# A change to a kernel

A Trainium2 kernel in raw Bass. Each change is traced through the code before it is run; then its result is given, and at the end why.

## The inputs

The reference program's inputs, by name, type and shape:

~~~text
x: float32 [8, 128, 128]
ctx_768: float32 [8, 128, 96]
mask_BxS_bf1: bool [8, 128]
mask_BxS2_bf1: bool [8, 128]
mask_BxS2_bk0: bool [8, 128]
L0_attn_Wq: float32 [128, 1024]
L0_attn_Wk: float32 [128, 1024]
L0_attn_Wv: float32 [128, 1024]
L0_attn_Wo: float32 [1024, 128]
L0_xattn_Wq: float32 [128, 512]
L0_xattn_Wk: float32 [96, 512]
L0_xattn_Wv: float32 [96, 512]
L0_xattn_Wout: float32 [512, 128]
L0_xattn_bout: float32 [128]
L0_ffn_router_w: float32 [8, 128]
L0_ffn_w1: float32 [8, 128, 512]
L0_ffn_b1: float32 [8, 512]
L0_ffn_w2: float32 [8, 512, 128]
L0_ffn_b2: float32 [8, 128]
L1_attn_Wq: float32 [16, 128, 64]
L1_attn_Wk: float32 [16, 128, 64]
L1_attn_Wv: float32 [16, 128, 64]
L1_attn_proj_w: float32 [128, 1024]
L1_attn_proj_b: float32 [128]
L1_xattn_Wq: float32 [128, 128]
L1_xattn_Wk: float32 [96, 128]
L1_xattn_Wv: float32 [96, 128]
L1_xattn_W_film_in: float32 [128, 256]
L1_xattn_b_film_in: float32 [256]
L1_xattn_W_film_out: float32 [128, 256]
L1_xattn_b_film_out: float32 [256]
L1_xattn_g_norm_in: float32 [128]
L1_xattn_b_norm_in: float32 [128]
L1_xattn_g_norm_out: float32 [128]
L1_xattn_b_norm_out: float32 [128]
L1_xattn_g_ffn: float32 [128]
L1_xattn_b_ffn: float32 [128]
L1_xattn_W1: float32 [128, 512]
L1_xattn_b1: float32 [512]
L1_xattn_W2: float32 [512, 128]
L1_xattn_b2: float32 [128]
L1_xattn_log_dt: float32 [128]
L1_xattn_A_re: float32 [128, 64]
L1_xattn_A_im: float32 [128, 64]
L1_xattn_C_re: float32 [128, 64]
L1_xattn_C_im: float32 [128, 64]
L1_xattn_D_skip: float32 [128]
L1_xattn_mod_gate: float32 []
L1_ffn_wqkv: float32 [2, 128, 1536]
L1_ffn_q_scale: float32 [2, 64]
L1_ffn_k_scale: float32 [2, 64]
L1_ffn_wo: float32 [2, 512, 128]
L1_ffn_ln_g: float32 [2, 128]
L1_ffn_ln_b: float32 [2, 128]
L1_ffn_w1: float32 [2, 128, 682]
L1_ffn_b1: float32 [2, 682]
L1_ffn_w2: float32 [2, 341, 128]
L1_ffn_b2: float32 [2, 128]
L2_attn_Wq: float32 [128, 128]
L2_attn_bq: float32 [128]
L2_attn_Wk: float32 [128, 128]
L2_attn_bk: float32 [128]
L2_attn_Wv: float32 [128, 128]
L2_attn_bv: float32 [128]
L2_attn_Wo: float32 [128, 128]
L2_attn_bo: float32 [128]
L2_attn_rel_k_emb: float32 [257, 8]
L2_attn_rel_v_emb: float32 [257, 8]
L2_xattn_Wq: float32 [128, 128]
L2_xattn_Wk: float32 [96, 128]
L2_xattn_Wv: float32 [96, 128]
L2_xattn_Wo: float32 [128, 128]
L2_ffn_gate_w: float32 [128, 8]
L2_ffn_w1: float32 [8, 128, 512]
L2_ffn_w2: float32 [8, 512, 128]
L3_attn_Wq_down: float32 [128, 1024]
L3_attn_Wk_down: float32 [128, 1024]
L3_attn_Wv_down: float32 [128, 1024]
L3_attn_Wq_up_c: float32 [64, 4]
L3_attn_Wq_up_e: float32 [64, 4]
L3_attn_Wk_up_c: float32 [64, 4]
L3_attn_Wk_up_e: float32 [64, 4]
L3_attn_Wv_up: float32 [64, 8]
L3_attn_Wc: float32 [128, 128]
L3_xattn_ln_x_g: float32 [96]
L3_xattn_ln_x_b: float32 [96]
L3_xattn_ln_l_g: float32 [128]
L3_xattn_ln_l_b: float32 [128]
L3_xattn_qn_g: float32 [64]
L3_xattn_kn_g: float32 [64]
L3_xattn_Wq: float32 [128, 128]
L3_xattn_Wkv: float32 [256, 96]
L3_xattn_Wlkv: float32 [256, 128]
L3_xattn_Wo: float32 [128, 128]
L3_xattn_bo: float32 [128]
L3_ffn_w_g: float32 [128, 8]
L3_ffn_c_fc: float32 [8, 128, 512]
L3_ffn_c_proj: float32 [8, 512, 128]
~~~

## The kernel

This version passes the check below. Parts that the changes do not touch are left out, as marked.

~~~python
import itertools
from contextlib import ExitStack
import numpy as np
import concourse.bass as bass
from concourse import mybir
LAYERS = (0, 1, 2, 3, 4, 5, 6, 7, 8, 9, 10, 11)
ALU = mybir.AluOpType
ACT = mybir.ActivationFunctionType
F32 = mybir.dt.float32
BF16 = mybir.dt.bfloat16
AX_X = mybir.AxisListType.X
ds = bass.ds
P = 128
# ... lines 14 to 47 left out
class Core:
# ... lines 49 to 67 left out
    def take_masks(self, dve):
        dve.wait_ge(self.inputs_loaded, 64)
        self.nc.vector.tensor_copy(self.text_on[:, :], self.text_bytes[:, :])
        self.nc.vector.tensor_scalar(self.key_bias[:, :], self.mask_bytes[:, 0:B * P], 1.0, FAR, ALU.subtract, ALU.mult)
# ... lines 72 to 77 stand in the diff
        m = Marks(self.ln_sem[engine], names, self.ln_passed[engine])
        self.ln_passed[engine] += len(m.names)
# ... lines 80 to 93 left out
def for_heads(bias, n=4):
    return bias.unsqueeze(1).broadcast_to([bias.shape[0], n, bias.shape[1]])
def layer_l0_xattn(core, tag, w):
    nc, ps, norm = core.nc, core.ps, NormInBlock(core)
    H, K = 8, 64
    CH = H * K // P
    S_BANKS, T_BANKS, F_BANKS, O_BANKS = (0, 1), (2, 3), (4, 5), (6, 7)
# ... lines 101 to 112 left out
        core.count(n) for n in (
            "ones_set", "x_out", "x_biased", "bank_filled", "bank_emptied", "attn_scores", "attn_tops", "attn_shifted",
            "attn_turned", "attn_exped", "attn_valued", "attn_inverse", "attn_normed", "attn_added"))
# ... lines 116 to 126 left out
    with nc.Block(tag, no_gpsimd_drain=True) as block:
        @block.gpsimd
        def _(pool):
# ... lines 130 to 133 left out
            for h in range(2):
                pool.wait_ge(norm.xn.sem, norm.batch(norm.xn, B // 2 * (h + 1) - 1))
                xs = core.x[:, B // 2 * h:B // 2 * (h + 1), :]
                nc.gpsimd.tensor_tensor(xs, xs, bo.unsqueeze(1).broadcast_to([P, B // 2, D]), ALU.add) \
# ... lines 138 to 140 left out
        def _(pe):
# ... lines 142 to 163 left out
            for fill in first:
                if fill == ("v", 0):
                    norm.pe(pe, 0, O_BANKS[0])
# ... lines 167 to 169 left out
            norm.pe(pe, 1, O_BANKS[1])
            for n in TURNS:
                if 0 <= n < B:
                    for par in range(2):
# ... lines 174 to 176 left out
                        for i in range(CH):
                            t = nc.tensor.transpose(ps[T_BANKS[par]][:, i * P:(i + 1) * P],
                                                    shift[:, par, i * P:(i + 1) * P], core.ident[:, :])
# ... lines 180 to 221 left out
        def _(act):
# ... lines 223 to 237 left out
            for fill in first:
                if fill == ("q", 0, 0):
                    act.wait_ge(norm.turned.sem, norm.half(norm.turned, 0))
                    nc.scalar.copy(core.xnT[:, half(0)], ps[O_BANKS[0]][:, :]).then_inc(x_out.sem, x_out.up())
# ... lines 242 to 253 left out
        def _(dve):
# ... lines 255 to 257 left out
            nc.vector.tensor_copy(core.xnT[:, half(1)], ps[O_BANKS[1]][:, :]).then_inc(x_out.sem, x_out.up())
# ... lines 259 to 296 left out
class NormInBlock:
    EVENTS = ("stats", "aggr", "eps", "rstd", "xn", "turned")
    def __init__(self, core, src=None, out=None, earlier=None):
        self.core, self.nc = core, core.nc
# ... lines 301 to 310 left out
        nc, core, half = self.nc, self.core, B // 2
# ... lines 312 to 321 left out
        core, half = self.core, B // 2
# ... lines 323 to 333 left out
        core, half = self.core, B // 2
# ... lines 335 to 338 left out
    def pe(self, pe, h, bank):
        for b in range(B // 2 * h, B // 2 * (h + 1)):
            pe.wait_ge(self.xn.sem, self.batch(self.xn, b))
            t = self.nc.tensor.transpose(self.core.ps[bank][:, b % 4 * P:(b % 4 + 1) * P], self.out[:, b, :],
                                         self.core.ident[:, :])
        t.then_inc(self.turned.sem, self.turned.up())
class SmallHeads:
# ... lines 346 to 348 left out
    def __init__(self, core, c, wo, more=None, o=None):
        self.core, self.nc, self.wo = core, core.nc, wo
# ... lines 351 to 382 left out
    def pe_masks(self, pe, p, bias):
        for n in (2 * p, 2 * p + 1):
            on, mask = bias(p // 2, n % 4)
            self.nc.tensor.matmul(self.by_head(self.core.ps[n % 4][:, :]), on, mask, start=True, stop=False)
    def pe_turn(self, pe, p):
        for n in (2 * p, 2 * p + 1):
# ... lines 389 to 391 left out
            for i in range(4):
                t = self.nc.tensor.transpose(self.core.ps[4 + n % 2][:, i * P:(i + 1) * P],
                                             self.shift[:, n % 4, i * P:(i + 1) * P], self.core.ident[:, :])
# ... lines 395 to 407 left out
    def pe_back(self, pe, b, bank):
        for j in range(4):
            t = self.nc.tensor.transpose(self.core.ps[bank][:, j * P:(j + 1) * P],
                                         self.oT[:, j * P:(j + 1) * P], self.core.ident[:, :])
        t.then_inc(self.back.sem, self.back.up())
    def pe_turn_out(self, pe, b, bank):
        self.nc.tensor.transpose(self.core.ps[bank][:, 0:P], self.o_of(b).rearrange("p h d -> p (h d)"),
                                 self.core.ident[:, :]).then_inc(self.turned_out.sem, self.turned_out.up())
    def pe_project(self, pe, b, bank):
# ... lines 417 to 424 stand in the diff
                pe.wait_ge(self.normed.sem, self.normed.at((p - 4) // 2))
                self.pe_turn_out(pe, (p - 4) // 2, 7)
            if p + 2 < self.STEPS:
                before_scores(p + 2)
                self.pe_free(pe, p + 2)
                self.pe_masks(pe, p + 2, bias)
                self.pe_products(pe, p + 2, False, True)
            if p % 2 and 0 <= (p - 3) // 2 < B:
                b = (p - 3) // 2
                pe.wait_ge(self.outs.sem, self.outs.at(b))
                if b > 0:
                    pe.wait_ge(self.added.sem, self.added.at(b - 1))
                self.pe_back(pe, b, 7)
            if 1 <= p <= self.STEPS:
                self.pe_values(pe, p - 1)
            if p % 2 == 0 and 0 <= (p - 4) // 2 < B:
                self.pe_project(pe, (p - 4) // 2, 7)
# ... lines 442 to 446 left out
    def dve_shift(self, dve, p):
        for n in (2 * p, 2 * p + 1):
            dve.wait_ge(self.tops.sem, self.tops.at(n))
            self.nc.vector.tensor_tensor(self.by_head(self.shift[:, n % 4, :]), self.by_head(self.core.ps[n % 4][:, :]),
                                         self.top[:, n % 4, :].unsqueeze(2).broadcast_to([P, 4, P]), ALU.add) \
                .then_inc(self.shifted.sem, self.shifted.up())
    def dve_norm(self, dve, b, bank):
# ... lines 454 to 457 left out
        self.nc.vector.tensor_tensor(self.o_of(b), o[:, :, 0:8],
                                     self.inv[:, b % 2, :].unsqueeze(2).broadcast_to([P, 16, 8]), ALU.mult) \
# ... lines 460 to 496 left out
def layer_l2_xattn(core, tag, w):
    nc, ps, norm = core.nc, core.ps, NormInBlock(core)
# ... lines 499 to 503 left out
        core.count(n) for n in ("ones_set", "keys_made", "values_made", "keys_out", "keys_read",
                                                "keys_out1", "values_out", "x_out", "queries_made", "queries_out"))
    half = lambda h: slice(h * BANK, h * BANK + BANK)
    made = lambda bank: ps[bank][:, :].rearrange("p (b h d) -> p b h d", b=4, h=16)
    with nc.Block(tag, no_gpsimd_drain=True) as block:
# ... lines 509 to 518 left out
        def _(pe):
# ... lines 520 to 534 left out
            def before_scores(p):
# ... lines 536 to 539 left out
                    pe.wait_ge(values_out.sem, values_out.at(1))
                if p == 8:
                    pe.wait_ge(keys_out1.sem, keys_out1.at(3))
# ... lines 543 to 549 stand in the diff
            act.wait_ge(*core.w_loaded[tag])
            act.wait_ge(keys_made.sem, keys_made.at(0))
            for i in range(4):
# ... lines 553 to 576 left out
def layer_l3_attn(core, tag, w):
    nc, ps, norm = core.nc, core.ps, NormInBlock(core)
# ... lines 579 to 586 left out
    (ones_set, eff_made, eff_out, x_out, made, rotated, k_summed, q_summed, keys_out, values_made, values_out) = (
        core.count(n) for n in ("ones_set", "eff_made", "eff_out", "x_out", "made", "rotated",
                                                "k_summed", "q_summed", "keys_out", "values_made", "values_out"))
    half = lambda h: slice(h * BANK, h * BANK + BANK)
    ORDER = (("k", eff_k[:, 0, :]), ("ks", eff_k[:, 1, :]), ("q", eff_q[:, 0, :]), ("qs", eff_q[:, 1, :]))
    with nc.Block(tag, no_gpsimd_drain=True) as block:
# ... lines 593 to 605 left out
        def _(pe):
# ... lines 607 to 633 left out
            def before_scores(p):
# ... lines 635 to 637 left out
                    pe.wait_ge(rotated.sem, rotated.at(3))
                if p in (0, 8):
# ... lines 640 to 646 stand in the diff
            act.wait_ge(*core.w_loaded[tag])
            for n, eff in enumerate((eff_q, eff_k)):
# ... lines 649 to 668 left out
        def _(dve):
# ... lines 670 to 673 left out
            def rotate(h):
                for n, (name, table) in enumerate((("k", cos), ("ks", sin), ("q", cos), ("qs", sin))):
                    dve.wait_ge(made.sem, made.at(4 * h + n))
                    nc.vector.tensor_tensor(rope[name][:, half(h)].rearrange("p (b t) -> p b t", t=P),
                                            ps[4 * h + n][:, :].rearrange("p (b t) -> p b t", t=P),
                                            table.unsqueeze(1).broadcast_to([P, 4, P]), ALU.mult) \
# ... lines 680 to 696 left out
        self.core, self.nc, self.tag = core, core.nc, tag
# ... lines 698 to 700 left out
        self.picks, self.before = [c.take(B, 8) for _ in range(2)], [c.take(B, 8) for _ in range(2)]
# ... lines 702 to 708 left out
    def pe(self, pe):
        for b in range(B):
            mm = self.nc.tensor.matmul(self.scores()[:, b * 8:(b + 1) * 8], self.core.xnT[:, b * P:(b + 1) * P], self.wr,
                                       start=True, stop=True)
        mm.then_inc(self.scored.sem, self.scored.up())
# ... lines 714 to 825 left out
def mixture(core, tag, c, w1, w2, act_func, route, aside=None):
    nc, ps, x, norm = core.nc, core.ps, core.x, NormInBlock(core)
# ... lines 828 to 830 left out
    UP_BANKS, Y_BANKS = (0, 1, 2, 3), (4, 5, 6)
# ... lines 832 to 837 left out
    with nc.Block(tag, no_gpsimd_drain=True) as block:
# ... lines 839 to 855 left out
        def _(pe):
            def up(u):
# ... lines 858 to 860 left out
                for i in range(HC):
                    if u > 0:
                        pe.wait_ge(up_out.sem, up_out.at((u - 1) * HC + i))
                    nc.tensor.matmul(ps[UP_BANKS[i]][:, :], wa[e % 2][:, i * P:(i + 1) * P], core.xnT[:, half(h)],
                                     start=True, stop=True).then_inc(up_made.sem, up_made.up())
            def down(u):
# ... lines 867 to 870 left out
                for t in range(4):
                    for i in range(HC):
# ... lines 873 to 878 stand in the diff
            pe.wait_ge(x_out.sem, x_out.at(1))
            route.pe(pe)
            for u in range(UNITS + 1):
                if u < UNITS:
                    up(u)
                if u == COUNTS_AT:
# ... lines 885 to 890 stand in the diff
            act.wait_ge(norm.turned.sem, norm.half(norm.turned, 0))
            nc.scalar.copy(core.xnT[:, half(0)], ps[Y_BANKS[0]][:, :]).then_inc(x_out.sem, x_out.up())
            route.act(act)
            core.load_table(act_func)
            for u in range(UNITS):
                if u >= 2:
                    act.wait_ge(down_made.sem, down_made.at(u - 2))
                for i in range(HC):
                    act.wait_ge(up_made.sem, up_made.at(u * HC + i))
                    nc.scalar.activation(hT[u % 2][:, i, :], ps[UP_BANKS[i]][:, :], act_func) \
# ... lines 901 to 927 left out
def over_experts(col):
    return col.unsqueeze(2).broadcast_to([P, B, 8])
# ... lines 930 to 955 left out
def layer_l3_ffn(core, tag, w, w1, w2):
    nc, ps, x, norm = core.nc, core.ps, core.x, NormInBlock(core)
# ... lines 958 to 965 left out
    UP_BANKS, Y_BANKS = (0, 1, 2, 3), (4, 5, 6)
# ... lines 967 to 970 left out
    made, back = [c.take(3, D) for _ in range(FIRST, LAST)], c.take(2 * B, D)
# ... lines 972 to 982 left out
    with nc.Block(tag, no_gpsimd_drain=True) as block:
# ... lines 984 to 1030 left out
        def _(pe):
            def up(j):
# ... lines 1033 to 1035 left out
                for i in range(HC):
                    if j > 0:
                        pe.wait_ge(up_out.sem, up_out.at((j - 1) * HC + i))
                    nc.tensor.matmul(ps[UP_BANKS[i]][:, 0:N(j)], wa[:, e, i * P:(i + 1) * P], tokens,
# ... lines 1040 to 1051 left out
            def turn(g):
# ... lines 1053 to 1057 left out
                else:
                    pe.wait_ge(emptied.sem, emptied.at(0))
# ... lines 1060 to 1065 stand in the diff
            pe.wait_ge(x_out.sem, x_out.at(1))
            route.pe(pe)
            for j in range(A):
# ... lines 1069 to 1086 left out
        def _(act):
# ... lines 1088 to 1097 left out
            for j in range(len(jobs)):
# ... lines 1099 to 1105 left out
                for i in range(HC):
                    act.wait_ge(up_made.sem, up_made.at(j * HC + i))
                    nc.scalar.activation(hT[j % 2][:, i, 0:N(j)], ps[UP_BANKS[i]][:, 0:N(j)], ACT.Gelu) \
# ... lines 1109 to 1166 left out
def layer_l0_ffn(core, tag, w, w1, w2):
    nc, ps, norm = core.nc, core.ps, NormInBlock(core)
# ... lines 1169 to 1182 left out
    UP_BANKS, DOWN_BANKS, TURN_BANK, OUT_BANKS = (0, 1, 2), (3, 4), 5, (6, 7)
# ... lines 1184 to 1187 left out
        core.count(n) for n in (
            "route_chain", "route_logits", "route_shifted", "route_exp", "route_by_token", "route_by_expert",
            "route_chosen", "route_gates", "route_picks", "route_counts", "x_out", "rows_loaded", "attn_tops",
            "attn_shifted", "attn_scores", "qk_out", "attn_projected", "attn_exped", "attn_valued", "attn_outs",
            "bank_filled", "bank_emptied", "attn_turned", "attn_added"))
# ... lines 1193 to 1196 left out
    with nc.Block(tag, no_gpsimd_drain=True) as block:
# ... lines 1198 to 1206 left out
        def _(pool):
            for h in range(2):
                norm.pool(pool, h)
            pool.wait_ge(weighed.sem, weighed.at(3))
# ... lines 1211 to 1223 stand in the diff
            nc.tensor.matmul(ps[3][:, 0:64], tri, flat(mask), start=True, stop=True).then_inc(counted.sem, counted.up())
            for b in range(B):
# ... lines 1226 to 1229 left out
                nc.tensor.matmul(ps[UP_BANKS[b % 3]][:, 0:E * CAP], core.xn[:, b, :],
# ... lines 1231 to 1235 left out
            def turn(task):
# ... lines 1237 to 1245 left out
                for i in range(4):
                    src = (scored if kind == "given" else yT)[:, 4 * h + i, first:last, :].rearrange("p e c -> p (e c)")
                    t = nc.tensor.transpose(ps[TURN_BANK][0:CAP * (last - first), i * P:(i + 1) * P], src,
                                            core.ident[:, :])
                t.then_inc(filled.sem, filled.up())
            for e in range(E + 3):
                if e < E:
                    for i in range(HC):
# ... lines 1254 to 1256 left out
                        nc.tensor.matmul(ps[UP_BANKS[m % 3]][:, 0:N], wa[:, e, i * P:(i + 1) * P],
# ... lines 1258 to 1281 left out
        def _(act):
# ... lines 1283 to 1288 left out
            for b in range(B):
                act.wait_ge(gathered.sem, gathered.at(b))
                nc.scalar.copy(taken[:, :, b, :], ps[UP_BANKS[b % 3]][:, 0:E * CAP].rearrange("p (e c) -> p e c", e=E)) \
                    .then_inc(copied.sem, copied.up())
            for e in range(E):
                if e >= 2:
                    act.wait_ge(down.sem, down.at(e - 2))
                for i in range(HC):
                    m = HC * e + i
                    act.wait_ge(up.sem, up.at(m))
                    nc.scalar.activation(hT[e % 2][:, i, :], ps[UP_BANKS[m % 3]][:, 0:N], ACT.Gelu,
                                         bias=b1[:, e, i:i + 1]).then_inc(gelu.sem, gelu.up())
        @block.vector
        def _(dve):
# ... lines 1303 to 1323 left out
            spread_out = lambda a, n: flat(a)[:, by_two(n)].unsqueeze(2).broadcast_to([P, 2 * E, CAP])
# ... lines 1325 to 1356 left out
def layer_l0_attn(core, tag, w):
    nc, ps, norm = core.nc, core.ps, NormInBlock(core)
# ... lines 1359 to 1361 left out
    both = c.take(2 * CH, D)
    ek, ekT, us, gg, mm = c.take(CH, P), c.take(CH * P), c.take(CH * P), c.take(CH, D), c.take(D)
    top, tot, inv = c.take(2, CH), c.take(2, CH), c.take(2, CH)
    K_BANKS, T_BANKS, U_BANKS, G_BANKS = (0, 1), (2, 3), (4, 5), (6, 7)
# ... lines 1366 to 1370 left out
        core.count(n) for n in (
            "x_out", "keys_out1", "keys_out", "keys_made", "attn_tops", "attn_exped", "attn_turned", "qk_out",
            "exped_left", "queries_made", "queries_out", "attn_shifted", "attn_scores", "attn_inverse", "attn_normed",
            "attn_valued", "attn_outs", "attn_projected", "attn_added"))
    with nc.Block(tag, no_gpsimd_drain=True) as block:
# ... lines 1376 to 1451 left out
        def _(act):
            def exps(b):
                for n in range(2):
                    act.wait_ge(tops.sem, tops.at(2 * b + n))
                    for i in range(4):
                        j = 4 * n + i
                        e = nc.scalar.activation(ek[:, j, :], ps[K_BANKS[n]][:, i * P:(i + 1) * P], ACT.Exp,
                                                 bias=top[:, b % 2, j:j + 1], accum_out=tot[:, b % 2, j:j + 1])
# ... lines 1460 to 1481 left out
        def _(dve):
# ... lines 1483 to 1493 left out
            for s in range(B + 2):
# ... lines 1495 to 1506 left out
                if 0 <= s - 1 < B:
                    dve.wait_ge(inverse.sem, inverse.at(s - 1))
                    for n in range(2):
                        dve.wait_ge(heads_made.sem, heads_made.at(2 * (s - 1) + n))
                        nc.vector.tensor_tensor(gg[:, chunks(n), :], by_chunk(ps[G_BANKS[n]][:, :]),
                                                inv[:, (s - 1) % 2, chunks(n)].unsqueeze(2).broadcast_to([P, 4, P]),
# ... lines 1513 to 1519 left out
def layer_l1_attn(core, tag, w):
    nc, ps, norm = core.nc, core.ps, NormInBlock(core)
    H, K, UNITS, STEPS = 16, 64, B // 2, 2 * B
    S_BANKS, T_BANKS, F_BANKS, O_BANKS = (0, 1), (2, 3), (4, 5), (6, 7)
# ... lines 1524 to 1539 left out
        core.count(n) for n in (
            "ones_set", "x_out", "bank_filled", "bank_emptied", "v_stored", "v_loaded0", "v_loaded1",
            "attn_scores", "attn_tops", "attn_shifted", "attn_turned", "attn_exped", "attn_valued", "attn_inverse",
            "attn_normed", "attn_added"))
# ... lines 1544 to 1556 left out
    with nc.Block(tag, no_gpsimd_drain=True) as block:
# ... lines 1558 to 1583 left out
        def _(pe):
# ... lines 1585 to 1590 left out
            def project(u, m):
# ... lines 1592 to 1596 left out
                else:
                    weight, first = (wq, 4 * (m - 4)) if m < 8 else (wk, 4 * (m - 8))
                    for i in range(4):
                        for n in range(2):
                            t = nc.tensor.matmul(
                                tokens(out[rows(n), i * P:(i + 1) * P]), weight[:, (first + i) * K:(first + i + 1) * K],
# ... lines 1603 to 1608 stand in the diff
                if 0 <= n < STEPS:
                    for i in range(2):
# ... lines 1611 to 1613 left out
                        for j in range(4):
                            t = nc.tensor.transpose(ps[T_BANKS[i]][:, j * P:(j + 1) * P],
                                                    shift[:, i, j * P:(j + 1) * P], core.ident[:, :])
# ... lines 1617 to 1643 left out
                if n == -5:
                    norm.pe(pe, 1, O_BANKS[1])
                if 0 <= n < STEPS:
# ... lines 1647 to 1651 left out
                    for i in range(2):
# ... lines 1653 to 1655 left out
                        for j in range(4):
                            t = nc.tensor.matmul(ps[O_BANKS[i]][:, j * (K + 1):(j + 1) * (K + 1)], prob[:, 4 * i + j, :],
                                                 vaug[:, b % 4, 8 * i + n % 2 * 4 + j, :], start=True, stop=True)
                        t.then_inc(valued.sem, valued.up())
                if 0 <= n - 1 < STEPS:
                    pe.wait_ge(normed.sem, normed.at(2 * (n - 1) + 1))
                    out = bank()
                    for j in range(4):
                        t = nc.tensor.transpose(out[:, j * P:(j + 1) * P], o[:, (n - 1) % 2, j, :], core.ident[:, :])
                    t.then_inc(filled.sem, filled.up())
                if finished(n) is not None:
                    pe.wait_ge(emptied.sem, emptied.at(place["yT", finished(n), 1]))
                    out = bank()
                    for i in range(2):
                        t = nc.tensor.transpose(out[:, i * P:(i + 1) * P], yT[:, i, :], core.ident[:, :])
                    t.then_inc(filled.sem, filled.up())
        @block.scalar
        def _(act):
# ... lines 1674 to 1694 left out
            nc.scalar.copy(core.xnT[:, half(0)], ps[O_BANKS[0]][:, :]).then_inc(x_out.sem, x_out.up())
            for n in TURNS:
# ... lines 1697 to 1701 left out
                if finished(n) is not None:
                    for i in range(2):
                        nc.scalar.activation(yT[:, :, rows(i)], tokens(bank()[:, 0:P]), ACT.Identity, bias=bp) \
# ... lines 1705 to 1718 left out
        def _(dve):
# ... lines 1720 to 1722 left out
            nc.vector.tensor_copy(core.xnT[:, half(1)], ps[O_BANKS[1]][:, :]).then_inc(x_out.sem, x_out.up())
# ... lines 1724 to 1749 left out
        super().__init__(core, out=out)
        self.first, self.chained = core.count("norm_first"), core.count("chained")
    def pool(self, pool, h):
        core, tt, rows = self.core, self.nc.gpsimd.tensor_tensor, slice(B // 2 * h, B // 2 * (h + 1))
# ... lines 1754 to 1763 left out
def layer_l3_xattn(core, tag, w):
    nc, ps = core.nc, core.ps
# ... lines 1766 to 1791 left out
        core.count(n) for n in (
            "ones_set", "qk_turned", "keys_out1", "keys_made", "values_made", "values_out", "squared", "reduced",
            "summed", "rooted", "united", "turned_half", "keys_out", "x_out", "x_biased", "qk_made", "made_squared",
            "made_reduced", "made_clamped", "made_rooted", "added_half", "keys_read", "queries_out", "queries_made",
            "qk_out", "attn_scores", "attn_tops", "attn_shifted", "attn_turned", "attn_exped", "attn_valued",
            "attn_inverse", "attn_normed", "attn_turned_out", "attn_outT", "attn_projected", "attn_added"))
    TURNS = range(-2, STEPS + 1)
    with nc.Block(tag, no_gpsimd_drain=True) as block:
        @block.gpsimd
        def _(pool):
# ... lines 1802 to 1809 left out
            for s in range(STEPS):
                pool.wait_ge(made_clamped.sem, made_clamped.at(s))
                nc.gpsimd.tensor_tensor(rn2, ss2, power[:, 0:8], ALU.pow).then_inc(made_rooted.sem, made_rooted.up())
                if s < 2:
                    pool.wait_ge(norm.xn.sem, norm.batch(norm.xn, B - 1))
                    xs = core.x[:, in_half(s), :]
                    nc.gpsimd.tensor_tensor(xs, xs, bo.unsqueeze(1).broadcast_to([P, B // 2, D]), ALU.add) \
                        .then_inc(biased.sem, biased.up())
        @block.tensor
        def _(pe):
            for n in range(2):
                for b in range(B // 2 * n, B // 2 * (n + 1)):
                    t = nc.tensor.transpose(ps[n][0:CTX, b % 4 * P:(b % 4 + 1) * P], core.ctxk[:, b, :], core.ident[:, :])
# ... lines 1823 to 1844 left out
            def make_values(s):
                if s > 0:
                    pe.wait_ge(queries_out.sem, queries_out.at(2 * (s - 1) + 1))
                for b in range(2 * s, 2 * s + 2):
                    t = nc.tensor.matmul(ps[5][:, b % 2 * P:(b % 2 + 1) * P], latT[:, b * P:(b + 1) * P], wvl,
# ... lines 1850 to 1855 stand in the diff
                    if s > 0:
                        pe.wait_ge(shifted.sem, shifted.at(2 * (s - 1) + 1))
# ... lines 1858 to 1866 left out
                if 0 <= s + 1 < STEPS:
                    pe.wait_ge(made_normed.sem, made_normed.at(s + 1))
                    pe.wait_ge(lat_values_out.sem, lat_values_out.at(s + 1))
                    for i in range(4):
                        t = nc.tensor.transpose(ps[5][:, i * P:(i + 1) * P], qk[:, i, :], core.ident[:, :])
# ... lines 1872 to 1874 left out
                if s == -1:
                    pe.wait_ge(keys_normed.sem, keys_normed.at(1))
                    for n in range(2):
                        for b in range(B // 2 * n, B // 2 * (n + 1)):
                            t = nc.tensor.transpose(ps[n][:, b % 4 * P:(b % 4 + 1) * P], normed_keys[:, b, :], core.ident[:, :])
                        t.then_inc(keys_turned.sem, keys_turned.up())
                if 0 <= s - 1 < STEPS:
# ... lines 1882 to 1884 left out
                    for i in range(2):
                        t = nc.tensor.transpose(ps[7][:, i * P:(i + 1) * P], o[:, i, :], core.ident[:, :])
                    t.then_inc(turned_out.sem, turned_out.up())
                if 0 <= s < STEPS:
                    for h in range(H):
# ... lines 1890 to 1894 left out
                        for i in range(4):
                            t = nc.tensor.transpose(ps[2 + h][:, i * P:(i + 1) * P], shift[:, h, i * P:(i + 1) * P],
                                                    core.ident[:, :])
# ... lines 1898 to 1918 left out
        def _(act):
            core.load_table(ACT.Exp)
            act.wait_ge(*core.w_loaded[tag])
            for n in range(2):
                act.wait_ge(context_turned.sem, context_turned.at(n))
                nc.scalar.activation(cnT[0:CTX, half(n)], ps[n][0:CTX, :], ACT.Identity, bias=bx[0:CTX], scale=gx[0:CTX]) \
# ... lines 1925 to 1934 left out
            for h in range(2):
                act.wait_ge(norm.turned.sem, norm.half(norm.turned, h))
                nc.scalar.activation(latT[:, half(h)], ps[6 + h][:, :], ACT.Identity, bias=bl, scale=gl) \
# ... lines 1938 to 1973 left out
        def _(dve):
# ... lines 1975 to 1984 left out
            def spread(rn):
                return rn.unsqueeze(2).broadcast_to([P, 8, K])
            for s in TURNS:
                if 0 <= s - 1 < STEPS:
# ... lines 1989 to 1992 left out
                    nc.vector.tensor_tensor(by_head(flat(o)), out[:, :, 0:K], inv.unsqueeze(2).broadcast_to([P, 4, K]),
# ... lines 1994 to 2000 left out
                if 0 <= s < STEPS:
# ... lines 2002 to 2005 left out
                    for h in range(H):
                        dve.wait_ge(tops.sem, tops.at(2 * s + h))
                        nc.vector.tensor_tensor(by_key(shift[:, h, :]), by_key(ps[h][:, :]),
                                                top[:, h, :].unsqueeze(2).broadcast_to([P, 2, 2 * P]), ALU.add) \
# ... lines 2010 to 2033 left out
def layer_l2_attn(core, tag, w):
    nc, ps, norm = core.nc, core.ps, NormInBlock(core)
# ... lines 2036 to 2060 left out
        core.count(n) for n in ("ones_set", "x_out", "queries_made", "keys_made", "values_made", "masked_out",
                                "queries_out", "keys_read", "keys_out", "values_out", "rel_made", "rel_out_act",
                                "rel_out_dve", "x_biased", "relv_made", "relv_act", "relv_dve", "relv_back",
                                "relv_inverse", "relv_normed", "relv_summed"))
    half = lambda h: slice(h * BANK, h * BANK + BANK)
    with nc.Block(tag, no_gpsimd_drain=True) as block:
        @block.gpsimd
        def _(pool):
# ... lines 2069 to 2080 left out
            nc.gpsimd.tensor_tensor(core.x[:, :, :], core.x[:, :, :], bo.unsqueeze(1).broadcast_to([P, B, D]),
# ... lines 2082 to 2084 left out
                nc.gpsimd.tensor_tensor(sm.o_of(b), sm.o_of(b), part[:, b % 2, :, :], ALU.add) \
                    .then_inc(relv_summed.sem, relv_summed.up())
# ... lines 2087 to 2092 stand in the diff
                pe.wait_ge(x_out.sem, x_out.at(h))
                nc.tensor.matmul(ps[4 + h][:, :], wq, core.xnT[:, half(h)], start=True, stop=True) \
# ... lines 2095 to 2121 left out
            def relative(p):
                for n in (2 * p, 2 * p + 1):
                    for i in range(4):
                        s = nc.tensor.matmul(ps[n % 4][:, i * P:(i + 1) * P], sm.prob_of(n)[:, i, :],
                                             core.ident[:, :], start=False, stop=(i == 3))
# ... lines 2127 to 2159 left out
            for step in range(B + 2):
                if step < B:
# ... lines 2162 to 2164 left out
                    for j in range(4):
                        t = nc.tensor.transpose(ps[step][:, j * P:(j + 1) * P], oR[:, step, j, :], core.ident[:, :])
# ... lines 2167 to 2173 left out
        def _(act):
# ... lines 2175 to 2179 left out
            for i in range(4):
                nc.scalar.activation(qm[:, i, half(0)], ps[4][:, :], ACT.Identity, scale=of_four[:, i:i + 1],
                                     bias=bq[:, i:i + 1]).then_inc(masked_out.sem, masked_out.up())
            nc.scalar.activation(sm.qT[:, half(0)], ps[4][:, :], ACT.Identity, bias=bq1) \
                .then_inc(queries_out.sem, queries_out.up())
            for h in range(2):
                act.wait_ge(keys_made.sem, keys_made.at(h))
                nc.scalar.activation(keys[:, half(h)], ps[6 + h][:, :], ACT.Identity, bias=bk[:, 0:1]) \
# ... lines 2188 to 2273 left out
def layer_l1_ffn(core, tag, w):
    nc, ps = core.nc, core.ps
# ... lines 2276 to 2278 left out
    A_BANKS, T_BANKS, QK_BANKS, O_BANKS = (0, 1), (2, 3), (4, 5), (6, 7)
# ... lines 2280 to 2282 left out
    X_BANK = ((6, 7), (4, 6))
    c = Carve(core.scratch)
    res, xn2, xn2T, moved = c.take(B, D), c.take(2, D), c.take(B * P), c.take(2, HF)
    sq, unit_, turned, cosed, rotated = (c.take(2, BANK) for _ in range(5))
# ... lines 2287 to 2310 left out
        core.count(n) for n in (
            "ones_set", "x_biased", "x_turned", "keys_out1", "x_out", "qk_made", "squared", "values_made", "values_out",
            "reduced", "summed", "rooted", "united", "turned_half", "added_half", "qk_turned", "qk_out", "attn_scores",
            "attn_tops", "attn_shifted", "attn_turned", "attn_exped", "attn_valued", "attn_inverse", "attn_normed",
            "attn_turned_out", "attn_outT", "attn_projected", "attn_added", "made_turned", "keys_out", "shift_dve",
            "made_reduced", "made_clamped", "made_rooted", "made_normed", "gated_up", "gated_gelu", "gated_gate",
# ... lines 2317 to 2319 left out
    with nc.Block(tag, no_gpsimd_drain=True) as block:
# ... lines 2321 to 2376 left out
        def _(pe):
            def turn_x(d, h):
# ... lines 2379 to 2382 left out
                else:
                    pe.wait_ge(joined.sem, joined.at(2 * (d - 1) + h))
                    pe.wait_ge(taken.sem, taken.at(hand_at(d, -1)))
                    for b in range(B // 2 * h, B // 2 * (h + 1)):
                        t = nc.tensor.transpose(ps[bank][:, b % 4 * P:(b % 4 + 1) * P], res[:, b, :], core.ident[:, :])
# ... lines 2388 to 2403 left out
            def turn_qk(g):
                for n in range(2):
# ... lines 2406 to 2408 left out
                    for i in range(4):
                        t = nc.tensor.transpose(ps[T_BANKS[n]][:, i * P:(i + 1) * P], rotated[:, n, i * P:(i + 1) * P],
                                                core.ident[:, :])
# ... lines 2412 to 2430 left out
            def turn_out(g):
                pe.wait_ge(normed.sem, normed.at(2 * g + 1))
                for i in range(4):
                    t = nc.tensor.transpose(ps[O_BANKS[0]][:, i * P:(i + 1) * P],
                                            o.rearrange("p h k -> p (h k)")[:, i * P:(i + 1) * P], core.ident[:, :])
                t.then_inc(turned_out.sem, turned_out.up())
            def turn_shifted(g):
                for n in range(2):
                    pe.wait_ge(shifted.sem, shifted.at(2 * g + n))
                    for i in range(4):
                        t = nc.tensor.transpose(ps[T_BANKS[n]][:, i * P:(i + 1) * P], shift[:, n, i * P:(i + 1) * P],
                                                core.ident[:, :])
                    t.then_inc(turned_s.sem, turned_s.up())
            def project_out(d, g):
# ... lines 2445 to 2447 left out
                for i in range(4):
                    m = nc.tensor.matmul(ps[O_BANKS[1]][:, Y_AT:Y_AT + D], oT[:, i, :], wo[d][:, i, :],
                                         start=(i == 0), stop=(i == 3))
                m.then_inc(projected.sem, projected.up())
            def hand(d, n, bank):
# ... lines 2453 to 2455 left out
                if n > 0:
                    pe.wait_ge(xn_made.sem, xn_made.at(2 * (g - 1) + 1))
                    t = nc.tensor.transpose(ps[bank][:, HF:HF + P], xn2[:, (g - 1) % 2, :], core.ident[:, :])
# ... lines 2459 to 2462 left out
            def value(g):
# ... lines 2464 to 2467 left out
                for n in range(2):
                    pe.wait_ge(exped.sem, exped.at(2 * g + n))
                    for i in range(4):
                        m = nc.tensor.matmul(ps[O_BANKS[n]][:, i * (K + 1):(i + 1) * (K + 1)], prob[:, n, i, :],
# ... lines 2472 to 2483 left out
            def down(d, h):
                pe.wait_ge(gated.sem, gated.at(chunk_at(d, h, CHUNKS - 1)))
                for t in range(4):
                    for i, m in enumerate(WIDTHS):
# ... lines 2488 to 2493 stand in the diff
            for d in range(DEPTH):
                if d == 0:
# ... lines 2496 to 2545 left out
        def _(act):
            def low(d, h):
                turned_x = norm.half(norm.turned, h) if d == 0 else x_turned.at(2 * (d - 1) + h)
                act.wait_ge(norm.turned.sem if d == 0 else x_turned.sem, turned_x)
                nc.scalar.copy(core.xnT[0:HF, half(h)], ps[X_BANK[d][h]][0:HF, :]).then_inc(x_low.sem, x_low.up())
# ... lines 2551 to 2559 left out
            def copy_out(g):
                act.wait_ge(turned_out.sem, turned_out.at(g))
                nc.scalar.copy(oT.rearrange("p i t -> p (i t)"), ps[O_BANKS[0]][:, :]).then_inc(outT.sem, outT.up())
            def take(d, n, bank):
                act.wait_ge(handed.sem, handed.at(hand_at(d, n)))
                if n > 0:
                    a = nc.scalar.activation(xn2T[:, (n - 1) * P:n * P], ps[bank][:, HF:HF + P], ACT.Identity,
                                             bias=lb[d], scale=lg[d])
# ... lines 2568 to 2570 left out
            def scale(g):
# ... lines 2572 to 2576 left out
                for part, src in ((0, res[:, g % 8, 0:HF]), (HF, moved[:, g % 2, :])):
                    nc.scalar.activation(xn2[:, g % 2, part:part + HF], src, ACT.Identity, bias=offset, scale=rstd) \
                        .then_inc(xn_made.sem, xn_made.up())
            def gelu(d, h, i):
# ... lines 2581 to 2584 left out
                nc.scalar.activation(gl[0:m, n % 2, :], ps[GATED_BANKS[h][i][1]][0:m, :], ACT.Gelu, bias=bg[d][0:m, i:i + 1]) \
# ... lines 2586 to 2643 left out
        def _(dve):
            def high(d, h):
# ... lines 2646 to 2648 left out
                nc.vector.tensor_copy(by_token(core.xnT[HF:P, half(h)])[:, :, 1:P],
                                      by_token(ps[X_BANK[d][h]][HF:P, :])[:, :, 0:P - 1]).then_inc(x_high.sem, x_high.up())
# ... lines 2651 to 2805 left out
    N, R, S = SSM, TAPS, SEGMENTS
# ... lines 2807 to 2870 left out
def top_attention(core, tag, c, spare, toe, wq, wk, wv, film, film_bias, gate, g_in, b_in, u, scale_out, shift_out):
    nc, ps, norm = core.nc, core.ps, NormInBlock(core)
# ... lines 2873 to 2895 left out
    with nc.Block(tag, no_gpsimd_drain=True) as block:
# ... lines 2897 to 3005 left out
        def _(act):
# ... lines 3007 to 3023 left out
            for t in TURNS:
                if 0 <= t - 1 < B:
# ... lines 3026 to 3029 left out
                    for h in range(H):
                        a = nc.scalar.activation(e_left[:, h, :], left[:, b % 2 * H + h, :], ACT.Exp,
                                                 bias=nmax[:, b % 2, h:h + 1], accum_out=tot_left[:, b % 2, h:h + 1])
                    a.then_inc(exped_left.sem, exped_left.up())
                if 0 <= t < B:
# ... lines 3035 to 3037 left out
                    for h in range(H):
                        a = nc.scalar.activation(e[:, h, :], s[:, t % 2 * H + h, :], ACT.Exp,
                                                 bias=nmax[:, t % 2, h:h + 1], accum_out=tot[:, t % 2, h:h + 1])
                    a.then_inc(exped.sem, exped.up())
                if 0 <= t - 2 < B:
# ... lines 3043 to 3047 left out
                    for n, out in enumerate((film_in[:, 0, :], scale_out[:, b, :])):
                        nc.scalar.activation(out, bank[:, n * P:(n + 1) * P], ACT.Identity, scale=gate,
                                             bias=core.ones[:, 0:1]).then_inc(film_out.sem, film_out.up())
# ... lines 3051 to 3328 left out
def build(nc, x_in, ctx_in, ctxk_in, masks_in, text_in, ssm_in, out, weights, experts):
    names = [LAYER_NAMES[n] for n in LAYERS]
    with ExitStack() as ctx:
# ... lines 3332 to 3377 left out
        with nc.Block("start", no_gpsimd_drain=True) as block:
            @block.sync
            def _(sp):
# ... lines 3381 to 3391 left out
                sp.dma_start(core.taken_dram[0:n * P, :].rearrange("(t p) d -> p t d", p=P),
                             core.zeros[:, :].unsqueeze(1).broadcast_to([P, n, D])).then_inc(core.taken_cleared, 16)
# ... lines 3394 to 3400 left out
            def _(pool):
# ... lines 3402 to 3419 left out
                nc.gpsimd.memset(core.ident[:, :], 0.0).then_inc(prepared, 1)
# ... lines 3421 to 3470 left out
~~~

## The check

Each version is built for the chip and then run in the instruction-level simulator with its race detector on. The run must end, and the outputs must be finite and agree with the reference within bounds. A version can fail by a data race, a semaphore race, a deadlock, NaN or inf, wrong values, a read of memory that it has not written, or a refusal by the build. The simulator fills memory that was never written with NaN and refuses most reads of bytes that still belong to an earlier tile.

## Change 1, to the kernel above

~~~diff
--- before.py
+++ after.py
@@ -72,6 +72,11 @@
         self.nc.vector.tensor_scalar(self.lat_key_bias[:, :, 0:P],
                                      self.mask_bytes[:, B * P:].rearrange("p (b k) -> p b k", b=B), 1.0, FAR,
                                      ALU.subtract, ALU.mult)
+    def keep_clock(self, bank, n):
+        out = self.ps[bank][:, :].rearrange("p (n k) -> p n k", k=P)
+        for _ in range(n):
+            self.nc.tensor.matmul(out, self.ident[:, :], self.ident[:, :].unsqueeze(1).broadcast_to([P, 4, P]),
+                                  start=True, stop=True)
     def load_table(self, func):
         self.nc.scalar.activation(self.unused[:, :], self.ones[:, 0:1], func)
     def ln_marks(self, engine, names):
@@ -417,8 +422,10 @@
         pe.wait_ge(self.outT.sem, self.outT.at(b))
         self.nc.tensor.matmul(self.core.ps[bank][:, P:P + D], self.o2[:, b % 2, :], self.wo, start=True, stop=True) \
             .then_inc(self.projected.sem, self.projected.up())
-    def pe(self, pe, bias, before_scores):
+    def pe(self, pe, bias, before_scores, first_wait):
         for p in range(-2, self.STEPS + 3):
+            if p == 0:
+                self.core.keep_clock(*first_wait)
             if 0 <= p < self.STEPS:
                 self.pe_turn(pe, p)
             if p % 2 == 0 and 0 <= (p - 4) // 2 < B:
@@ -543,7 +550,7 @@
                     pe.wait_ge(queries_out.sem, queries_out.at(1))
             sm.pe(pe, lambda b, j: (core.ones_bf[32 * j:32 * j + 1, :],
                                     core.key_bias[32 * j:32 * j + 1, b * P:(b + 1) * P].unsqueeze(1)
-                                    .broadcast_to([1, 4, P])), before_scores)
+                                    .broadcast_to([1, 4, P])), before_scores, (6, 1))
         @block.scalar
         def _(act):
             core.load_table(ACT.Exp)
@@ -640,7 +647,7 @@
                     pe.wait_ge(q_summed.sem, q_summed.at(p // 8))
                     pe.wait_ge(keys_out.sem, keys_out.at(p // 2 + 3))
             sm.pe(pe, lambda b, j: (core.ident_bf[:, :], core.causal_bf[:, :].unsqueeze(1).broadcast_to([P, 4, P])),
-                  before_scores)
+                  before_scores, (6, 0))
         @block.scalar
         def _(act):
             core.load_table(ACT.Exp)
@@ -873,6 +880,7 @@
                         mm = nc.tensor.matmul(ps[Y_BANKS[u % 3]][:, t * P:(t + 1) * P], hT[h][:, i, t * P:(t + 1) * P],
                                               wb[e % 2][:, i, :], start=(i == 0), stop=(i == HC - 1))
                 mm.then_inc(down_made.sem, down_made.up())
+            core.keep_clock(UP_BANKS[0], 3)
             for h in range(2):
                 norm.pe(pe, h, Y_BANKS[h])
             pe.wait_ge(*core.w_loaded[tag])
@@ -885,6 +893,7 @@
                     route.pe_counts(pe)
                 if u > 0:
                     down(u - 1)
+            core.keep_clock(UP_BANKS[0], 1)
         @block.scalar
         def _(act):
             core.load_table(ACT.Exp)
@@ -1060,6 +1069,7 @@
                 for t in range(groups[g].start, groups[g].stop):
                     m = nc.tensor.transpose(ps[TURN_BANKS[g]][:, t % 4 * P:(t % 4 + 1) * P], taken[:, t, :], core.ident[:, :])
                 m.then_inc(filled.sem, filled.up())
+            core.keep_clock(UP_BANKS[0], 2)
             for h in range(2):
                 norm.pe(pe, h, Y_BANKS[h])
             pe.wait_ge(*core.w_loaded[tag])
@@ -1211,13 +1221,16 @@
             conv_kernels(core, pool, 2)
         @block.tensor
         def _(pe):
+            core.keep_clock(0, 3)
             for h in range(2):
                 norm.pe(pe, h, OUT_BANKS[h])
             for h in range(2):
                 pe.wait_ge(x_out.sem, x_out.at(h))
             pe_logits(core, pe, tag, wr, logits_done)
+            core.keep_clock(2, 1)
             pe.wait_ge(ready.sem, ready.at(0))
             nc.tensor.transpose(ps[1][0:64, 0:P], flat(prob), core.ident[:, :]).then_inc(turned.sem, turned.up())
+            core.keep_clock(2, 2)
             pe.wait_ge(chosen.sem, chosen.at(0))
             nc.tensor.transpose(ps[2][:, 0:64], left, core.ident[0:64, 0:64]).then_inc(back.sem, back.up())
             pe.wait_ge(masked.sem, masked.at(0))
@@ -1603,6 +1616,7 @@
                                 tokens(core.xnT[:, 2 * u * P:2 * u * P + 2 * P])[:, :, rows(n)], start=True, stop=True)
                 t.then_inc(filled.sem, filled.up())
             pe.wait_ge(*core.w_loaded[tag])
+            core.keep_clock(O_BANKS[0], 2)
             norm.pe(pe, 0, O_BANKS[0])
             pe.wait_ge(x_out.sem, x_out.at(0))
             for n in TURNS:
@@ -1850,6 +1864,8 @@
                                          start=True, stop=True)
                 t.then_inc(lat_values.sem, lat_values.up())
             for s in TURNS:
+                if s == 0:
+                    core.keep_clock(7, 3)
                 if 0 <= s < STEPS:
                     pe.wait_ge(queries_out.sem, queries_out.at(2 * s + 1))
                     pe.wait_ge(keys_out.sem, keys_out.at(1))
@@ -2087,6 +2103,7 @@
         @block.tensor
         def _(pe):
             pe.wait_ge(*core.w_loaded[tag])
+            core.keep_clock(2, 3)
             for h in range(2):
                 norm.pe(pe, h, h)
             for h in range(2):
@@ -2488,6 +2505,7 @@
                         mm = nc.tensor.matmul(ps[DOWN_BANK[h]][:, t * P:(t + 1) * P], hT[h][0:m, i, t * P:(t + 1) * P],
                                               w2[d][0:m, i, :], start=(i == 0), stop=(i == CHUNKS - 1))
                 mm.then_inc(down_made.sem, down_made.up())
+            core.keep_clock(X_BANK[0][0], 2)
             for h in range(2):
                 turn_x(0, h)
             pe.wait_ge(*core.w_loaded[tag])
~~~

### Trace

1. Hunks in order.
   - `Core.keep_clock(bank, n)`: n matmuls of `self.ident` by a broadcast `[P, 4, P]` of `self.ident` into the whole bank, `start=True, stop=True`, no wait, no increment.
   - `SmallHeads.pe` gains `first_wait` and runs `keep_clock(*first_wait)` at p = 0.
   - `layer_l2_xattn` passes `(6, 1)`; `layer_l3_attn` passes `(6, 0)`.
   - `mixture`: bank 0, 3 at the start; bank 0, 1 after the unit loop.
   - `layer_l3_ffn`: bank 0, 2 at the start.
   - `layer_l0_ffn`: bank 0, 3 at the start; bank 2, 1 after `pe_logits`; bank 2, 2 after the `turned` transpose.
   - `layer_l1_attn`: bank 6, 2 before `norm.pe(pe, 0, O_BANKS[0])`.
   - `layer_l3_xattn`: bank 7, 3 at s = 0.
   - `layer_l2_attn`: bank 2, 3 after the weights wait.
   - `layer_l1_ffn`: bank `X_BANK[0][0]` = 6, 2 before `turn_x(0, 0)`.

2. Operand legality. The output is `self.ps[bank][:, :]`, 512 columns, viewed as `[P, 4, P]`: 4 * 128 = 512. The banks take whole 512-column tiles elsewhere, for example `ps[4 + h][:, :]` with a `half(h)` slice of BANK columns. The Trainium skill's PSUM page limits one matmul to a 2 KiB bank, 512 fp32, so the size is exactly met. The moving operand has a zero step in a free dimension; `core.causal_bf[:, :].unsqueeze(1).broadcast_to([P, 4, P])` has the same form in the same role. Stationary and moving operands are the same tensor, hence one dtype. Each element sums at most one 1 and zeros, so the result is finite.

3. Who writes `ident`? `nc.gpsimd.memset(core.ident[:, :], 0.0)` in the "start" block, with the rest of its filling left out. It is a constant already read by every layer's transposes. Some new calls read it earlier in their block than before, but `layer_l3_xattn` transposes `ps[n]` with `core.ident` as its first PE instruction with no wait. That also shows PE writing banks 0 and 1 at once after a block boundary.

4. Does stale accumulation state harm anyone? Each new matmul sets `has_written` on the full bank. A later group without a clearing first matmul in that bank would add to identity values. Bank 0 in `mixture`: the first `up` has `start=True`. Bank 6 in `layer_l1_attn` and `layer_l1_ffn`: transposes come next and overwrite. Bank 2 in `layer_l0_ffn`: the `back` transpose overwrites columns 0:64. Scores in `relative` use `start=False`, but `pe_products` precedes them with `start=True`. No printed group lacks a starting matmul.

5. Block-start calls. In `mixture`, `layer_l3_ffn`, `layer_l0_ffn`, `layer_l1_attn`, `layer_l2_attn` and `layer_l1_ffn` the call comes before any PE product of that block, so no engine can be reading a result of this block from that bank. The next writer is PE again, and the TensorE page states that matmuls start and complete in program order. Readers such as `nc.scalar.copy(core.xnT[:, half(0)], ps[O_BANKS[0]][:, :])` wait on `norm.turned`, incremented by a later PE instruction. These close.

6. End of `mixture`. At u = UNITS only `down(UNITS - 1)` runs, then bank 0 is written. ACT reads `ps[UP_BANKS[0]]` for unit UNITS - 1, i = 0. Could that read still be open? `down` multiplies `hT[h][:, i, ...]` for every i, which ACT makes from banks 0..3, so it must wait for `up_out` of the last unit; that wait is in lines 867 to 870, left out, but the data need forces it. The i = 0 read is then finished. Y banks are 4, 5, 6, untouched. The following block starts after this one ends.

7. `layer_l0_ffn` middle. Sequence: logits; bank 2 once; wait `ready`; `ps[1]` transpose; bank 2 twice; wait `chosen`; `ps[2][:, 0:64]` transpose; then `ps[3]`. Is bank 2 holding live data before `back`? Norm uses 6 and 7, `turned` uses 1, and counts use 3. The bank inside `pe_logits` is left out; if it were 2 its reader would race. The numbering 1, 2, 3 afterwards suggests 0, without proving it. After `back` no new call touches bank 2, so its reader sees true values.

8. `layer_l3_attn`, count 0. At p = 0 would bank 6 be free? `rotate(1)` reads `ps[4 * h + n]`, so n = 2 is bank 6, and the visible wait `rotated.at(3)` covers only banks 0..3. A matmul there would look dangerous, but `for _ in range(n)` with n = 0 emits none. Only an access pattern is formed. This closes on the zero.

9. `layer_l2_xattn`, `(6, 1)`. Trips: p = -2 runs `before_scores(0)`, masks and products for banks 0, 1; p = -1 does banks 2, 3; p = 0 writes bank 6, then `pe_turn(0)` to banks 4, 5. At p = 1 comes `pe_values`, bank left out. Which set-up product used bank 6, and is its reader waited for? Visible waits: `values_out.at(1)`, and only at p = 8 `keys_out1.at(3)` and `queries_out.at(1)`. If half 1 of keys or queries sat in bank 6, the new matmul would race. The sibling `layer_l2_attn` puts queries in `4 + h` and keys in `6 + h`, making bank 6 keys half 0, whose copies scores at p = 0 need. The bank lines here (520 to 534) are left out, so this stays open.

10. Other callers of `SmallHeads.pe`: two are printed, both updated. `layer_l2_attn` has its own `relative(p)`, a shape that `pe` has no slot for, so a third caller missing the argument is not indicated.

11. `layer_l3_xattn`, bank 7 at s = 0. Earlier use: ACT reads `ps[6 + h]` into `latT`, h = 1 being bank 7. At s = -1 PE waits `made_normed.at(0)` and `lat_values_out.at(0)`, for results of queries built from `latT`. The printed ACT loop copies both halves consecutively before its later work, and ScalarE is a strict FIFO, so a later ACT result would cover h = 1. The chain passes through left-out lines. The `turned_out` use of bank 7 begins at s = 1, and its transpose overwrites columns written by PE itself. No live value is visible at s = 0.

12. Weighing. No semaphore or wait order changes, so deadlock and semaphore races have no source. Wrong values would need a live bank overwritten. The riskiest accesses are bank 6 in `layer_l2_xattn` and bank 7 in `layer_l3_xattn`. The former is closed by `before_scores(0)`, if bank 6 held keys half 0; the latter by the wait on `made_normed.at(0)`. The zero count in `layer_l3_attn`, where bank 6 would be live, fits banks chosen with care. The forecast is a pass, with a data race as the main alternative.

Verdict before the run: it passes the check (chance of passing: 73 in 100).

### Result

The version passed the check. It also gave the right result on a Trainium2 chip.

## Why change 1 passed

A near version failed with a data race:

~~~text
PsumBankConflict: PSUM bank conflict (core 0): DVE READ(bank6) and the earlier PE WRITE(bank6) both use PSUM bank 6, partitions 0-31, and nothing orders them: the earlier instruction is PE instruction #4819 and engine DVE is only synchronized with PE instructions through #4813.
Prior Instruction I-12290 :  PE Matmult out=[dt.float32@bank6_set:[[512, 128], [1, 512]]] in=[dt.float32@ident_set:[[128, 128], [0, 4], [1, 128]], dt.float32@ident_set:[[128, 128], [1, 128]]] start_tensor_calc=True stop_tensor_calc=True tile_size=(128, 128) tile_position=(0, 0) 
[cut]
~~~

From that version to this one:

~~~diff
--- before.py
+++ after.py
@@ -426,5 +426,5 @@
         for p in range(-2, self.STEPS + 3):
             if p == 0:
-                self.core.keep_clock(6, first_wait)
+                self.core.keep_clock(*first_wait)
             if 0 <= p < self.STEPS:
                 self.pe_turn(pe, p)
@@ -551,5 +551,5 @@
             sm.pe(pe, lambda b, j: (core.ones_bf[32 * j:32 * j + 1, :],
                                     core.key_bias[32 * j:32 * j + 1, b * P:(b + 1) * P].unsqueeze(1)
-                                    .broadcast_to([1, 4, P])), before_scores, 1)
+                                    .broadcast_to([1, 4, P])), before_scores, (6, 1))
         @block.scalar
         def _(act):
@@ -648,5 +648,5 @@
                     pe.wait_ge(keys_out.sem, keys_out.at(p // 2 + 3))
             sm.pe(pe, lambda b, j: (core.ident_bf[:, :], core.causal_bf[:, :].unsqueeze(1).broadcast_to([P, 4, P])),
-                  before_scores, 2)
+                  before_scores, (6, 0))
         @block.scalar
         def _(act):
~~~

The place that could break most easily is bank 6 at p = 0 in `layer_l3_attn`. `rotate(h)` on DVE reads `ps[4 * h + n][:, :]`, so h = 1, n = 2 reads bank 6. The visible wait `rotated.at(3)` covers only h = 0, that is banks 0 to 3. Nothing printed makes PE wait for the h = 1 read before p = 0.

This version passes `(6, 0)`, and `for _ in range(n)` then emits no matmul. The near version called `keep_clock(6, first_wait)` with 2. Its run stopped on a DVE read of bank 6 against a PE write of all 512 columns whose input is `ident` with a zero step of count 4, the form only `keep_clock` gives. DVE was synchronized only through PE #4813, and the write is #4819. The message names no layer. The diff places it in `layer_l3_attn`: `layer_l2_xattn` keeps bank 6 and count 1 in both versions, only the 2 became 0, and the race went away. That the DVE read is the one in `rotate(1)` is inferred from the printed code.

The rule comes from the message and the Trainium skill's PSUM page: two engines may not use one bank and quadrant unordered. The page adds that hardware raises `PSUM_COLLISION` and does not stall. Program order on PE covers the other calls against later PE writers. The older readers in left-out lines are settled for the simulator by this run, and the chip run gave the right result.

The trace in hindsight. The forecast was right. Step 8 decided it: it found bank 6 read by `rotate(1)`, only banks 0 to 3 covered, and the call closed by a count of 0, which is what the near version's run bears out. Steps 6, 7, 9 and 11 rested partly on left-out lines; step 7 guessed the logits bank from numbering, and step 9 borrowed the bank layout of `layer_l2_attn`. The pass settles, for the race detector, the doubts over bank 6 in `layer_l2_xattn`, bank 7 in `layer_l3_xattn` and bank 2 in `layer_l0_ffn`, without showing which waits close them.

To carry over. When filler matmuls without waits are added to a PE stream, list for each call the last reader of that bank on another engine and the PE wait that covers it, and take the repeat count into account, since a count of zero writes nothing.
